# A change to a kernel

A Trainium2 kernel in raw Bass for eight cores. Each change is traced through the code before it is run; then its result is given, and at the end why.

## The inputs

From the reference program:

~~~python
kernel_name = 'mk_cond_seq_d4_seqx_r4_31fcd0'
~~~

The reference program's inputs, by name, type and shape, before any split over the cores:

~~~text
x: float32 [16, 256, 256]
cond_2048: float32 [16, 512]
mask_BxSx1_fk1: float32 [16, 256, 1]
mask_BxS_ff1: float32 [16, 256]
mask_BxS_ik0: int32 [16, 256]
L0_cond_ln_w: float32 [256]
L0_cond_ln_b: float32 [256]
L0_cond_Wq: float32 [256, 256]
L0_cond_bq: float32 [256]
L0_cond_Wk: float32 [256, 256]
L0_cond_bk: float32 [256]
L0_cond_Wv: float32 [256, 256]
L0_cond_bv: float32 [256]
L0_cond_W_emb: float32 [512, 512]
L0_cond_b_emb: float32 [512]
L0_cond_ln2_w: float32 [256]
L0_cond_ln2_b: float32 [256]
L0_cond_W_out: float32 [256, 256]
L0_cond_b_out: float32 [256]
L1_cond_norm_w: float32 [256]
L1_cond_norm_b: float32 [256]
L1_cond_q_w: float32 [256, 256]
L1_cond_q_b: float32 [256]
L1_cond_k_w: float32 [256, 256]
L1_cond_k_b: float32 [256]
L1_cond_v_w: float32 [256, 256]
L1_cond_v_b: float32 [256]
L1_cond_emb_w: float32 [512, 512]
L1_cond_emb_b: float32 [512]
L1_cond_sb_norm_w: float32 [256]
L1_cond_sb_norm_b: float32 [256]
L1_cond_out_w: float32 [256, 256]
L1_cond_out_b: float32 [256]
L2_cond_norm_scale: float32 [256]
L2_cond_norm_bias: float32 [256]
L2_cond_Wq: float32 [256, 256]
L2_cond_bq: float32 [256]
L2_cond_Wk: float32 [256, 256]
L2_cond_bk: float32 [256]
L2_cond_Wv: float32 [256, 256]
L2_cond_bv: float32 [256]
L2_cond_film_emb_W: float32 [512, 512]
L2_cond_film_emb_b: float32 [512]
L2_cond_film_norm_scale: float32 [256]
L2_cond_film_norm_bias: float32 [256]
L2_cond_film_out_W: float32 [256, 256]
L2_cond_film_out_b: float32 [256]
L3_cond_ln_g: float32 [256]
L3_cond_ln_b: float32 [256]
L3_cond_ada_w: float32 [768, 512]
L3_cond_ada_b: float32 [768]
L3_cond_in_proj_w: float32 [1024, 256]
L3_cond_conv_w: float32 [512, 4]
L3_cond_conv_b: float32 [512]
L3_cond_x_proj_w: float32 [96, 512]
L3_cond_dt_proj_w: float32 [512, 64]
L3_cond_dt_proj_b: float32 [512]
L3_cond_A_log: float32 [512, 16]
L3_cond_D_param: float32 [512]
L3_cond_out_proj_w: float32 [256, 512]
~~~

## The kernel

This version passes the check below. Parts that the changes do not touch are left out, as marked.

~~~python
from contextlib import ExitStack
import numpy as np
import concourse.bass as bass
from concourse import mybir
F32 = mybir.dt.float32
BF16 = mybir.dt.bfloat16
I32 = mybir.dt.int32
ALU = mybir.AluOpType
ACT = mybir.ActivationFunctionType
AX = mybir.AxisListType
P = 128
CORES = 8
B, T, D = 2, 256, 256
E = 512
TT = T // P
FT = D // P
KE = E // P
BT = B * T
EPS = 1e-5
LANES = range(B)
LINEAR_STEP = {0: 0, 2: 1}
HEADS = (8, 16, 16)
DI, N, RANK, TAPS = 2 * D, 16, 64, 4
MT = DI // P
# ... lines 25 to 27 left out
BLOCKS = BT // P
SH = HEADS[1]
DH = D // SH
HG = 4
GROUPS_OF_HEADS = SH // HG
HEAD_ROWS = P // HG
MAX_ROW, MASK_ROW = DH, DH + 1
PADDED = GROUPS_OF_HEADS * P
VW = 32
# ... lines 37 to 42 left out
ROWS = {0: ("bq", "bv", "b_out"), 1: ("bv", "b_out"), 2: ("bq", "bv", "b_out")}
class Signal:
    def __init__(self, sem, per=1):
        self.sem, self.per = sem, per
    def nth(self, step, n):
        return step * self.per + n
def wait(eng, signal, step, n=1):
    eng.wait_ge(signal.sem, signal.nth(step, n))
def k_tiles(dram):
    return dram.rearrange("(k p) n -> p k n", p=P)
def columns_of(vectors):
    at, views = 0, {}
# ... lines 55 to 58 left out
def stay_warm(pe, spare, ident, n):
    for _ in range(n):
        pe.matmul(spare[:, 0:P], ident[:], ident[:], start=True, stop=True)
class Persistent:
    def __init__(self, nc, ctx):
        def sb(name, shape, dt=F32):
            return ctx.enter_context(nc.sbuf_tensor(name, shape, dt))
        self.x = sb("x_rows", [P, B * TT, D])
        self.ident = sb("ident", [P, P])
        self.vectors = sb("vectors", [P, VECTOR_COLUMNS])
        self.col = columns_of(self.vectors)
# ... lines 70 to 74 left out
        self.gate = sb("gate", [P, B, D])
# ... lines 76 to 81 left out
        self.eps = sb("eps", [P, TT])
# ... lines 83 to 85 left out
def attention_layers(nc, a, keep):
    used = []
    with ExitStack() as ctx:
        def sb(name, shape, dt=F32):
            return ctx.enter_context(nc.sbuf_tensor(name, shape, dt))
# ... lines 91 to 97 left out
        x, ident, col = keep.x, keep.ident, keep.col
        w = [sb("w0", [P, FT, 4, D]), None, sb("w2", [P, FT, 4, D])]
        Q, K, V, OUT = range(4)
        w_pad, w_vo = sb("w1_padded", [P, FT, 2, PADDED]), sb("w1_vo", [P, FT, 2, D])
        row_store = [sb(f"row_vectors{l}", [P, len(ROWS[l]), D]) for l in range(3)]
        row = [{n: row_store[l][:, i, :] for i, n in enumerate(ROWS[l])} for l in range(3)]
# ... lines 104 to 115 left out
        gate_b = sb("gate_b", [P, D])
        emb_w = [sb(f"emb_w{l}", [P, KE, (3 if l == 3 else 2) * D]) for l in range(4)]
# ... lines 118 to 120 left out
        rows = lanes("rows", [P, TT, D])
        feats = lanes("feats", [P, FT, T])
# ... lines 123 to 127 left out
        q_rows = lanes("q_rows", [P, TT, D])
        q_max = lanes("q_max", [P, TT * max(HEADS)])
        q_rsum = lanes("q_rsum", [P, TT * max(HEADS)])
        q_feats = lanes("q_feats", [P, FT, T])
        v_rows = lanes("v_rows", [P, TT, D])
        v_bias = lanes("v_bias", [P, TT, D])
        att = lanes("att", [P, FT, P])
        y = lanes("y", [P, TT, D])
        mask_pad = lanes("mask_pad", [P, T])
        k_pad = lanes("k_pad", [P, GROUPS_OF_HEADS, T])
# ... lines 138 to 147 stand in the diff
        bank_b = [ctx.enter_context(nc.psum_tensor(f"bank_b_{p}", [P, 1024], F32)) for p in LANES]
# ... lines 149 to 161 stand in the diff
            return bank[:, 0:TT * D].rearrange("p (t f) -> p t f", t=TT)
        def by_group(bank):
# ... lines 164 to 169 stand in the diff
            return x[:, p * TT:(p + 1) * TT, :]
        x_in = [sem(f"x_in{p}") for p in LANES]
        vec_in, cond_in, mask_in = sem("vec_in"), sem("cond_in"), [sem(f"mask_in{l}") for l in range(3)]
# ... lines 173 to 175 left out
        gate_b_in = sem("gate_b_in")
        made, ident_made, filled, keep_made = sem("made"), sem("ident_made"), sem("filled"), sem("keep_made")
        eps_added = [sem(f"eps_added_{p}") for p in LANES]
        cond_ready, emb_rowed, emb_copied, emb_done, mod_step = (
            sem(n) for n in ("cond_ready", "emb_rowed", "emb_copied", "emb_done", "mod_step"))
        pad_made = signals("pad_made")
        gate_done, gate_ready, rate_step = (sem(n) for n in ("gate_done", "gate_ready", "rate_step"))
        N_FILLS = 3 * B
        x_stats, x_rstd, x_normed = signals("x_stats"), signals("x_rstd"), signals("x_normed")
        x_turned, feats_ready = signals("x_turned"), signals("feats_ready")
        v_done, v_read, v_ready = signals("v_done"), signals("v_read"), signals("v_ready")
        y_ready, y_stats, y_rstd, y_normed = signals("y_ready"), signals("y_stats"), signals("y_rstd"), signals("y_normed")
        h_turned, h_ready, out_done = signals("h_turned"), signals("h_ready"), signals("out_done")
        bias_kept = signals("bias_kept")
        bias_added, x_ready = signals("bias_added"), signals("x_ready")
        k_done, k_biased, k_masked, k_exp = signals("k_done"), signals("k_biased"), signals("k_masked"), signals("k_exp")
# ... lines 192 to 194 left out
        q_done, q_read, q_maxed = signals("q_done"), signals("q_read"), signals("q_maxed")
        q_shifted, q_exp = signals("q_shifted"), signals("q_exp")
        q_summed, q_inverted = signals("q_summed"), signals("q_inverted")
        q_turned, q_ready = signals("q_turned"), signals("q_ready")
        att_done, att_ready, y_done = signals("att_done"), signals("att_ready"), signals("y_done")
        key_done, key_ready, query_done, query_ready = (
            signals(n) for n in ("key_done", "key_ready", "query_done", "query_ready"))
        raw_done, max_ready = signals("raw_done"), signals("max_ready")
# ... lines 203 to 217 stand in the diff
            for m in range(FT):
                for k in range(FT):
                    last = pe.matmul(by_feat(bank)[:, m, :], weight[:, k, m * P:(m + 1) * P], source[:, k, :],
                                     start=(k == 0), stop=(k == FT - 1))
            last.then_inc(done.sem, 1)
        MOD_STEPS = 5
        def embed_rows(pe, l):
            pe.wait_ge(cond_ready, 1)
            pe.wait_ge(emb_in[l], 16)
            for k in range(KE):
                last = pe.matmul(emb_bank[l][k * HEAD_ROWS:(k + 1) * HEAD_ROWS, :], cond_wide[:, k, :],
                                 emb_w[l][:, k, 0:2 * D], start=True, stop=True)
            if l == 3:
                for k in range(KE):
                    last = pe.matmul(gate_bank[k * HEAD_ROWS:(k + 1) * HEAD_ROWS, 0:D], cond_wide[:, k, :],
                                     emb_w[l][:, k, 2 * D:3 * D], start=True, stop=True)
            last.then_inc(emb_rowed, 1)
        def embed_columns(pe, l):
            pe.wait_ge(emb_copied, l + 1)
            for m in range(2 * FT):
                last = pe.matmul(emb_ps[l][:, m, :], emb_rows[l][:, m * P:(m + 1) * P], pick[:], start=True, stop=True)
            last.then_inc(emb_done, 1)
        def embed_gate(pe):
            for b in LANES:
                last = pe.matmul(gate_ps[:, b, :], pick_wide[:, b, :], emb_rows[3][:, 2 * D:3 * D], start=True, stop=True)
            last.then_inc(gate_done, 1)
# ... lines 244 to 274 stand in the diff
                wait(pe, k_normed[p] if v_first else k_exp[p], 0 if v_first else i)
                for t in range(TT):
                    for f in range(FT):
                        last = pe.transpose(by_row(bank_b[p])[:, t, f * P:(f + 1) * P],
# ... lines 279 to 285 stand in the diff
                wait(pe, k_ready[p], i)
                for f in range(FT):
                    for t in range(TT):
                        last = pe.matmul(bank_a[p][:, f * P:(f + 1) * P], att_w[p][:, t, f * P:(f + 1) * P],
# ... lines 290 to 296 stand in the diff
                for t in range(TT):
                    for f in range(FT):
                        last = pe.matmul(by_row(bank_b[p])[:, t, f * P:(f + 1) * P], q_feats[p][:, f, t * P:(t + 1) * P],
                                         att[p][:, f, :], start=True, stop=True)
# ... lines 301 to 399 stand in the diff
                for f in range(FT):
                    last = act.activation(feats[p][:, f, :], by_feat(bank_a[p])[:, f, :], ACT.Identity,
                                          bias=col[f"ln_b{l}"][:, f:f + 1], scale=col[f"ln_w{l}"][:, f:f + 1])
                last.then_inc(feats_ready[p].sem, 1)
        def scalar_end(act, l):
            act.wait_ge(mod_step, MOD_STEPS * (l + 1))
# ... lines 406 to 412 stand in the diff
            i = LINEAR_STEP[l]
            for p in LANES:
                wait(act, k_masked[p], i)
                for f in range(FT):
                    last = act.activation(k_feats[p][:, f, :], k_feats[p][:, f, :], ACT.Exp, bias=k_negmax[p][:, f:f + 1],
# ... lines 418 to 422 left out
            act.activation(q_rows[0][:], q_rows[0][:], ACT.Exp).then_inc(q_exp[0].sem, 1)
            for p in LANES:
                wait(act, k_turned[p], i)
                act.activation(k_rows[p][:], by_row(bank_b[p]), ACT.Copy).then_inc(k_ready[p].sem, 1)
            wait(act, q_shifted[1], i)
            act.activation(q_rows[1][:], q_rows[1][:], ACT.Exp).then_inc(q_exp[1].sem, 1)
            for p in LANES:
                wait(act, q_turned[p], i)
                act.activation(q_feats[p][:], by_feat(upper(bank_b[p])), ACT.Copy).then_inc(q_ready[p].sem, 1)
        def copy_rows(act, l):
            act.wait_ge(emb_rowed, l + 1)
            last = act.activation(emb_rows[l][:, 0:2 * D], emb_bank[l], ACT.Copy)
            if l == 3:
                last = act.activation(emb_rows[l][:, 2 * D:3 * D], gate_bank[:, 0:D], ACT.Copy)
            last.then_inc(emb_copied, 1)
        def scalar_softmax(act):
# ... lines 439 to 465 stand in the diff
            dve.tensor_scalar(gain[l][:], emb[l][:, scale, :], 1.0, None, ALU.add).then_inc(mod_step, 1)
            dve.wait_ge(mod_step, n + 2)
            dve.tensor_tensor(keep.mod_scale[l][:], gain[l][:], col[f"mod_w{l}"].unsqueeze(2).broadcast_to([P, FT, B]),
                              ALU.mult).then_inc(mod_step, 1)
            dve.tensor_tensor(gain[l][:], gain[l][:], col[f"mod_b{l}"].unsqueeze(2).broadcast_to([P, FT, B]), ALU.mult)\
               .then_inc(mod_step, 1)
            dve.wait_ge(mod_step, n + 4)
            dve.tensor_tensor(keep.mod_shift[l][:], gain[l][:], emb[l][:, shift, :], ALU.add).then_inc(mod_step, 1)
        def row_stats(dve, p, source, done):
            for t in range(TT):
                dve.bn_stats(stats[p][:, t, :], source[:, t, :])
            dve.drain()
            for t in range(TT):
                last = dve.bn_aggr(mean_var[p][:, t, :], stats[p][:, t, :])
            last.then_inc(done.sem, 1)
        def row_norm(dve, p, l, source, rstd_done, done):
            wait(dve, rstd_done, l)
            for t in range(TT):
                last = dve.tensor_scalar(rows[p][:, t, :], source[:, t, :], mean_var[p][:, t, 0:1], rstd[p][:, t:t + 1],
                                         ALU.subtract, ALU.mult)
# ... lines 486 to 491 stand in the diff
                                   keep_row[l][:, p * TT:(p + 1) * TT].unsqueeze(2).broadcast_to([P, TT, D]), ALU.mult)\
                    .then_inc(bias_kept[p].sem, 1)
        def gpsimd_rstd(pool, l, after):
            for p in LANES:
                if after == "x":
                    row_rstd(pool, p, l, x_stats[p], x_rstd[p], 2 * l + 1)
                else:
                    row_rstd(pool, p, l, y_stats[p], y_rstd[p], 2 * l + 2)
        def row_rstd(pool, p, l, stats_done, done, nth):
            wait(pool, stats_done, l)
# ... lines 502 to 519 stand in the diff
                    row_norm(dve, p, l, y[p], y_rstd[p], y_normed[p])
            else:
                for p in LANES:
                    wait(dve, y_ready[p], l)
                    row_stats(dve, p, y[p], y_stats[p])
                for p in LANES:
# ... lines 526 to 542 stand in the diff
                    dve.tensor_scalar(mask_bias[p][:], key_mask[l][:, p, :], 1.0, 1e6, ALU.subtract, ALU.mult)\
                       .then_inc(mask_made[p].sem, 1)
                else:
                    dve.tensor_scalar(mask_bias[p][:], key_mask[l][:, p, :], 1.0, -1e30, ALU.is_equal, ALU.mult)\
                       .then_inc(mask_made[p].sem, 1)
            for p in LANES:
# ... lines 549 to 553 left out
                last.then_inc(k_biased[p].sem, 1)
                wait(dve, k_biased[p], i)
                dve.tensor_reduce(k_negmax[p][:], k_feats[p][:], AX.X, ALU.max, negate=True).then_inc(k_masked[p].sem, 1)
            for p in LANES:
                wait(dve, q_done[p], i)
                dve.tensor_tensor(q_rows[p][:], by_row(bank_a[p]), row[l]["bq"].unsqueeze(1).broadcast_to([P, TT, D]),
                                  ALU.add).then_inc(q_read[p].sem, 1)
# ... lines 561 to 575 left out
            for p in LANES:
                wait(dve, v_done[p], l)
# ... lines 578 to 583 left out
            for p in LANES:
                wait(dve, att_done[p], i)
                wait(dve, k_inverted[p], i)
                got = bank_a[p][:, 0:FT * P].rearrange("p (f e) -> p f e", e=P)
# ... lines 588 to 607 left out
        def pad_key_mask(dve):
            dve.wait_ge(mask_in[1], 16 * B)
            for p in LANES:
                dve.tensor_scalar(mask_pad[p][:], mask_pad[p][:], 1.0, 1e6, ALU.subtract, ALU.mult).then_inc(pad_made[p].sem, 1)
        def vector_softmax(dve):
            l = 1
            def keys(p):
# ... lines 615 to 662 stand in the diff
                              .broadcast_to([P, TT * SH, DH]), ALU.mult).then_inc(y_ready[p].sem, 1)
        with nc.Block() as block:
            @block.sync
            def _(sp):
                for p in LANES:
                    sp.dma_start(x_lane(p), a["x"][p].rearrange("(t p) d -> p t d", p=P)).then_inc(x_in[p], 16)
                for first in (Q, V):
# ... lines 670 to 672 left out
                sp.dma_start(emb_w[0][:], k_tiles(a["emb_w"][0])).then_inc(emb_in[0], 16)
                sp.dma_start(w_pad[:], a["w1_padded"].rearrange("(k p) m n -> p k m n", p=P)).then_inc(w_in[1], 16)
                sp.dma_start(w_vo[:], a["w1_vo"].rearrange("(k p) m n -> p k m n", p=P)).then_inc(w_in[1], 16)
                sp.dma_start(row_store[1][:], a["rows"][1].partition_broadcast(P)).then_inc(w_in[1], 16)
                for p in LANES:
                    sp.dma_start(mask_pad[p][:], a["mask"][1][p]).then_inc(mask_in[1], 16)
                for l in (1, 2, 3):
                    sp.dma_start(emb_w[l][:], k_tiles(a["emb_w"][l])).then_inc(emb_in[l], 16)
                sp.dma_start(gate_b[:], a["gate_b"].partition_broadcast(P)).then_inc(gate_b_in, 16)
# ... lines 682 to 686 left out
                sp.dma_start(row_store[2][:], a["rows"][2].partition_broadcast(P)).then_inc(w_in[2], 16)
# ... lines 688 to 690 left out
            def _(pool):
# ... lines 692 to 701 left out
                for j in range(KE):
                    pool.memset(cond_wide[:, j, B:HEAD_ROWS], 0.0).then_inc(filled, 1)
# ... lines 704 to 720 left out
                wait(pool, bias_kept[B - 1], 0)
# ... lines 722 to 735 left out
                pool.wait_ge(ident_made, 1)
                make(pool.tensor_tensor(keep.skip[:], ident[:].unsqueeze(1).broadcast_to([P, MT, P]),
                                        col["d"].unsqueeze(2).broadcast_to([P, MT, P]), ALU.mult))
# ... lines 739 to 746 stand in the diff
                pe.wait_ge(ident_made, 1)
                stay_warm(pe, upper(bank_b[0]), ident, 12)
                tensor_begin(pe, 0)
                pe.wait_ge(w0_in[0], 16)
# ... lines 751 to 763 stand in the diff
                tensor_end(pe, 2)
            @block.scalar
            def _(act):
                act.dma_start(keep.vectors[:], a["vectors"]).then_inc(vec_in, 16)
                act.dma_start(row_store[0][:], a["rows"][0].partition_broadcast(P)).then_inc(w_in[0], 16)
# ... lines 769 to 771 left out
                act.wait_ge(cond_in, 16)
                act.wait_ge(filled, KE)
                act.activation(cond_wide[:, :, 0:B], cond[:], ACT.Silu).then_inc(cond_ready, 1)
# ... lines 775 to 791 stand in the diff
                dve.tensor_scalar(keep.decay_rate[:], keep.decay_rate[:], -1.0, None, ALU.mult).then_inc(rate_step, 1)
# ... lines 793 to 799 stand in the diff
                dve.tensor_scalar(keep2[:], keep2_raw[:], 1.0, None, ALU.not_equal).then_inc(keep_made, 1)
# ... lines 801 to 807 stand in the diff
                for p in LANES:
                    wait(dve, x_ready[p], 2)
    nc.all_engine_barrier()
# ... lines 811 to 814 left out
PAIRS = N // 2
LAG = 2
TAIL = 4
def mamba(nc, a, keep, out):
# ... lines 819 to 822 left out
    with ExitStack() as ctx:
        def sb(name, shape, dt=F32):
            return ctx.enter_context(nc.sbuf_tensor(name, shape, dt))
        def ps(name, shape):
            return ctx.enter_context(nc.psum_tensor(name, shape, F32))
        def sem(name):
            return ctx.enter_context(nc.semaphore(name))
        col, ident, x = keep.col, keep.ident, keep.x
# ... lines 831 to 833 left out
        rows = [sb(f"m_rows_{p}", [P, TT, D]) for p in LANES]
        feats = sb("m_feats", [P, FT, BT])
# ... lines 836 to 855 left out
        def bank(i):
# ... lines 857 to 864 left out
        x_stats, x_rstd, x_normed = sem("m_x_stats"), sem("m_x_rstd"), sem("m_x_normed")
        eps_added, gated = sem("m_eps_added"), sem("gated")
        x_turned, feats_ready = sem("m_x_turned"), sem("m_feats_ready")
# ... lines 868 to 881 left out
        out_done, out_ready = sem("m_out_done"), sem("m_out_ready")
# ... lines 883 to 912 left out
        def see_part(eng, b, q):
            j, at = q - (MT - 1) * PAIRS, lane_columns(b)
            return eng.tensor_tensor(seen[q % NS][:, :, at], state[q % NH][:, :, at], c_rep[:, 2 * j:2 * j + 2, at], ALU.mult)
        with nc.Block() as block:
            @block.sync
            def _(sp):
# ... lines 919 to 928 left out
                sp.wait_ge(keep.stored, 16 * B)
            @block.gpsimd
            def _(pool):
                for b in LANES:
                    pool.wait_ge(x_stats, b + 1)
                    pool.tensor_tensor(rstd[b][:], mean_var[b][:, :, 1], keep.eps[:], ALU.add).then_inc(eps_added, 1)
                    pool.wait_ge(eps_added, b + 1)
                    pool.tensor_tensor(rstd[b][:], rstd[b][:], keep.minus_half[:], ALU.pow).then_inc(x_rstd, 1)
# ... lines 937 to 940 left out
                for b in LANES:
                    pool.tensor_tensor(keep.gated_out_w[:, b], keep.out_w[:],
                                       keep.gate[:, b, :].unsqueeze(1).broadcast_to([P, MT, D]), ALU.mult).then_inc(gated, 1)
# ... lines 944 to 966 left out
            def _(pe):
                def project_in(out_tile, e, done):
# ... lines 969 to 971 left out
                    last.then_inc(done, 1)
# ... lines 973 to 991 left out
                def make_inflow(m, i):
# ... lines 993 to 1000 left out
                    for k in range(BLOCKS):
                        for r in range(P // rows_each):
                            at = slice(r * rows_each, (r + 1) * rows_each)
                            tile = (fours if count == 4 else twos)[:, r * BT:(r + 1) * BT]
                            target = tile.rearrange("p (t k j) -> p t k j", k=BLOCKS, j=count)[:, :, k, :]
# ... lines 1006 to 1028 left out
                def turn_y_last(b):
                    m, target = MT - 1, lane_bank[b]
# ... lines 1031 to 1189 left out
            def _(dve):
# ... lines 1191 to 1236 left out
                def scan_part(b, n):
                    s, i, at = (MT - 1) * N + n, group_of(n), lane_columns(b)
# ... lines 1239 to 1286 left out
        keep = Persistent(nc, ctx)
        attention_layers(nc, a, keep)
        mamba(nc, a, keep, out)
def kernel(**inputs):
# ... lines 1291 to 1319 left out
    def padded_mask(m):
        rows = np.ones((len(m), HG, HEAD_ROWS, T), m.dtype)
# ... lines 1322 to 1326 left out
    vector.update(bk0=columns(layer[0]["bk"]), bk2=columns(layer[2]["bk"]), bq1=columns(pad_bias["bq"].reshape(-1)),
                  bk1=columns(pad_bias["bk"].reshape(-1)))
    vector.update(emb_b3=columns(ssm["ada_b"][0:2 * D]), mod_w3=columns(ssm["ln_g"]), mod_b3=columns(ssm["ln_b"]),
                  conv=ssm["conv_w"].reshape(MT, P, TAPS).transpose(1, 0, 2).reshape(P, MT * TAPS),
                  conv_b=columns(ssm["conv_b"]), dt_b=columns(ssm["dt_proj_b"]), d=columns(ssm["D_param"]),
                  a_log=ssm["A_log"].reshape(MT, P, N).transpose(1, 0, 2).reshape(P, MT * N))
# ... lines 1333 to 1339 left out
        "rows": [tensor(f"rows{l}", [np.stack([layer[l][n] for n in ROWS[l]])]) for l in range(3)],
# ... lines 1341 to 1344 left out
        "emb_w": [tensor(f"emb_w{l}", [layer[l]["emb_w"] if l < 3 else ssm["ada_w"].T]) for l in range(4)],
        "gate_b": tensor("gate_b", [ssm["ada_b"][2 * D:3 * D]]),
# ... lines 1347 to 1357 left out
~~~

## The check

Each version is built for the chip and then run in the instruction-level simulator with its race detector on. The run must end, and the outputs must be finite and agree with the reference within bounds. A version can fail by a data race, a semaphore race, a deadlock, NaN or inf, wrong values, a read of memory that it has not written, or a refusal by the build. The simulator fills memory that was never written with NaN and refuses most reads of bytes that still belong to an earlier tile.

## Change 1, to the kernel above

~~~diff
--- before.py
+++ after.py
@@ -138,10 +138,11 @@
         q_pad = lanes("q_pad", [P, GROUPS_OF_HEADS, T])
         negmax = lanes("negmax", [P, TT, GROUPS_OF_HEADS, P])
         flat = [t[:].rearrange(pattern) for t, pattern in
-                ((emb_w[0], "p k n -> p (k n)"), (w[0], "p k m n -> p (k m n)"), (emb_w[1], "p k n -> p (k n)"),
-                 (emb_w[2], "p k n -> p (k n)"))]
+                ((emb_w[0], "p k n -> p (k n)"), (w[0], "p k m n -> p (k m n)"), (emb_w[1], "p k n -> p (k n)"))]
+        warm = sb("warm", [P, TT])
         v_heads = lanes("v_heads", [P, TT, SH, VW])
-        probs = [flat[2 + j].rearrange("p (h s t) -> p h s t", h=HG, s=TT) for j in range(2)]
+        probs = [t[:, at:at + HG * T].rearrange("p (h s t) -> p h s t", h=HG // 2, s=TT)
+                 for t, at in ((flat[0], HG * T), (flat[1], HG * T), (flat[2], 0), (flat[2], HG * T))]
         y_heads = [flat[p][:, 0:HG * T].rearrange("p (g t) -> p g t", t=T) for p in LANES]
         y_rsum = lanes("y_rsum", [P, TT * SH])
         bank_a = [ctx.enter_context(nc.psum_tensor(f"bank_a_{p}", [P, 1024], F32)) for p in LANES]
@@ -149,13 +150,17 @@
         banks = [bank_a, bank_b]
         def upper(bank):
             return bank[:, 512:1024]
-        emb_bank = [upper(bank) for bank in (bank_b[1], bank_a[0], bank_b[0], bank_b[1])]
-        emb_ps = [upper(bank_b[1])[:, i * 2 * FT * B:(i + 1) * 2 * FT * B].rearrange("p (m b) -> p m b", b=B)
-                  for i in (0, 0, 1, 2)]
+        emb_bank = [upper(bank) for bank in (bank_b[1], bank_a[0], bank_b[1], bank_a[0])]
+        emb_ps = [upper(bank)[:, 0:2 * FT * B].rearrange("p (m b) -> p m b", b=B)
+                  for bank in (bank_b[1], bank_b[1], bank_a[0], bank_b[1])]
         gate_bank = upper(bank_a[1])
-        gate_ps = gate_bank.rearrange("p (b d) -> p b d", b=B)
-        score_bank = [(bank_a[p], bank_b[p]) for p in LANES]
-        head_bank = [bank_b[1], bank_a[1]]
+        gate_ps = upper(bank_b[0]).rearrange("p (b d) -> p b d", b=B)
+        key_slot, query_slot = [bank_a[p] for p in LANES], [bank_b[p] for p in LANES]
+        value_slot = [bank_a[1], upper(bank_a[1])]
+        raw_ring = [(bank_a[0], bank_b[0]), (bank_a[1], bank_b[1], bank_a[0])]
+        score_ring = (bank_b[0], bank_a[0], bank_a[1])
+        max_slot = [bank_b[0], bank_b[1]]
+        head_slot, turn_slot = bank_b[1], [bank_a[0], bank_b[1]]
         def by_feat(bank):
             return bank[:, 0:FT * T].rearrange("p (f t) -> p f t", f=FT)
         def by_row(bank):
@@ -164,6 +169,10 @@
             return bank[:].rearrange("p (g t) -> p g t", g=GROUPS_OF_HEADS)
         def by_pair(bank):
             return bank[:].rearrange("p (h s t) -> p h s t", h=HG // 2, s=TT)
+        h_turn = [[by_feat(bank_a[1]), by_feat(upper(bank_a[1]))] if l == 1 else [by_feat(bank_a[p]) for p in LANES]
+                  for l in range(3)]
+        h_out = [[by_row(bank_b[0]), by_row(upper(bank_b[0]))] if l == 1 else [by_row(bank_b[p]) for p in LANES]
+                 for l in range(3)]
         def by_head(rows_tile, heads):
             return rows_tile.rearrange("p t (h e) -> p (t h) e", h=heads)
         def x_lane(p):
@@ -203,15 +212,15 @@
         max_turned, query_shifted = signals("max_turned"), signals("query_shifted")
         scores_done, exp_ready, pv_done = signals("scores_done"), signals("exp_ready"), signals("pv_done")
         yh_ready, yh_turned, y_inverted = signals("yh_ready"), signals("yh_turned"), signals("y_inverted")
-        def turn_rows(pe, bank, source, done):
+        def turn_rows(pe, target, source, done):
             for f in range(FT):
                 for t in range(TT):
-                    last = pe.transpose(by_feat(bank)[:, f, t * P:(t + 1) * P], source[:, t, f * P:(f + 1) * P], ident[:])
+                    last = pe.transpose(target[:, f, t * P:(t + 1) * P], source[:, t, f * P:(f + 1) * P], ident[:])
             last.then_inc(done.sem, 1)
-        def project_rows(pe, bank, source, weight, done):
+        def project_rows(pe, target, source, weight, done):
             for t in range(TT):
                 for k in range(FT):
-                    last = pe.matmul(by_row(bank)[:, t, :], source[:, k, t * P:(t + 1) * P], weight[:, k, :],
+                    last = pe.matmul(target[:, t, :], source[:, k, t * P:(t + 1) * P], weight[:, k, :],
                                      start=(k == 0), stop=(k == FT - 1))
             last.then_inc(done.sem, 1)
         def project_feats(pe, bank, source, weight, done):
@@ -244,31 +253,33 @@
         def tensor_begin(pe, l):
             for p in LANES:
                 wait(pe, x_normed[p], l)
-                turn_rows(pe, bank_a[p], rows[p], x_turned[p])
+                turn_rows(pe, by_feat(bank_a[p]), rows[p], x_turned[p])
+        def turn_normed_y(pe, l, p):
+            wait(pe, y_normed[p], l)
+            turn_rows(pe, h_turn[l][p], rows[p], h_turned[p])
+        def project_h(pe, l, p):
+            wait(pe, h_ready[p], l)
+            project_rows(pe, h_out[l][p], feats[p], w_vo[:, :, 1, :] if l == 1 else w[l][:, :, OUT, :], out_done[p])
         def tensor_end(pe, l):
             for p in LANES:
-                if l == 1 and p == 1:
-                    stay_warm(pe, upper(bank_b[0]), ident, 14)
-                wait(pe, y_normed[p], l)
-                turn_rows(pe, bank_a[p], rows[p], h_turned[p])
-            if l < 2:
+                turn_normed_y(pe, l, p)
+            if l == 0:
                 stay_warm(pe, upper(bank_a[1]), ident, 4)
             for p in LANES:
-                wait(pe, h_ready[p], l)
-                project_rows(pe, bank_b[p], feats[p], w_vo[:, :, 1, :] if l == 1 else w[l][:, :, OUT, :], out_done[p])
+                project_h(pe, l, p)
         def tensor_linear(pe, l):
             i, v_first = LINEAR_STEP[l], l == 2
             for p in LANES:
                 wait(pe, feats_ready[p], l)
                 project_feats(pe, bank_b[p], feats[p], w[l][:, :, K, :], k_done[p])
             for p in LANES:
-                project_rows(pe, bank_a[p], feats[p], w[l][:, :, Q, :], q_done[p])
+                project_rows(pe, by_row(bank_a[p]), feats[p], w[l][:, :, Q, :], q_done[p])
             if l == 0:
                 pe.wait_ge(w0_in[1], 16)
             else:
-                pe.wait_ge(gate_ready, 1)
-            for p in LANES:
-                project_rows(pe, upper(bank_a[p]), feats[p], w[l][:, :, V, :], v_done[p])
+                pe.wait_ge(mod_step, 3 * MOD_STEPS)
+            for p in LANES:
+                project_rows(pe, by_row(upper(bank_a[p])), feats[p], w[l][:, :, V, :], v_done[p])
             if l == 0:
                 embed_rows(pe, 0)
             for p in LANES:
@@ -279,7 +290,7 @@
                                             k_feats[p][:, f, t * P:(t + 1) * P], ident[:])
                 last.then_inc(k_turned[p].sem, 1)
             wait(pe, q_exp[0], i)
-            turn_rows(pe, upper(bank_b[0]), q_rows[0], q_turned[0])
+            turn_rows(pe, by_feat(upper(bank_b[0])), q_rows[0], q_turned[0])
             att_w, att_x = (v_rows, k_rows) if v_first else (k_rows, v_rows)
             for p in LANES:
                 wait(pe, v_ready[p], l)
@@ -290,7 +301,7 @@
                                          att_x[p][:, t, f * P:(f + 1) * P], start=(t == 0), stop=(t == TT - 1))
                 last.then_inc(att_done[p].sem, 1)
             wait(pe, q_exp[1], i)
-            turn_rows(pe, upper(bank_b[1]), q_rows[1], q_turned[1])
+            turn_rows(pe, by_feat(upper(bank_b[1])), q_rows[1], q_turned[1])
             for p in LANES:
                 wait(pe, att_ready[p], i)
                 wait(pe, q_ready[p], i)
@@ -301,99 +312,116 @@
                 last.then_inc(y_done[p].sem, 1)
             if l == 0:
                 embed_columns(pe, 0)
-        def project_padded(pe, p, n, done):
-            bank = score_bank[p][n]
-            for g in range(GROUPS_OF_HEADS):
+            else:
+                embed_rows(pe, 3)
+                embed_columns(pe, 3)
+                embed_gate(pe)
+        PAIRS_OF_HEADS = SH // 2
+        def project_padded(pe, p, target, n, done, halves):
+            for g in range(2 * halves[0], 2 * halves[-1] + 2):
                 for k in range(FT):
-                    last = pe.matmul(by_group(bank)[:, g, :], w_pad[:, k, 1 - n, g * P:(g + 1) * P], feats[p][:, k, :],
+                    last = pe.matmul(by_group(target[p])[:, g, :], w_pad[:, k, 1 - n, g * P:(g + 1) * P], feats[p][:, k, :],
                                      start=(k == 0), stop=(k == FT - 1))
                 if g % 2 == 1:
                     last.then_inc(done[p].sem, 1)
         def head_rows(tile, j, g):
             return tile[j * HEAD_ROWS:(j + 1) * HEAD_ROWS, g, :]
-        def scores(pe, banks_of, left, right, g, done):
+        def scores(pe, slots, left, right, g, done):
             for half in range(TT):
                 for j in range(HG):
-                    last = pe.matmul(by_pair(banks_of[j // 2])[:, j % 2, half, :],
+                    last = pe.matmul(by_pair(slots[j // 2])[:, j % 2, half, :],
                                      head_rows(left, j, g)[:, half * P:(half + 1) * P], head_rows(right, j, g),
                                      start=True, stop=True)
             last.then_inc(done.sem, 1)
-        def raw_scores(pe, p, g, s):
-            scores(pe, score_bank[s], q_pad[p], k_pad[p], g, raw_done[p])
+        def raw_slot(p, u):
+            return raw_ring[p][u % len(raw_ring[p])]
+        def raw_scores(pe, p, g):
+            free = 2 * g + 2 - len(raw_ring[p])
+            if free > 0:
+                wait(pe, max_ready[p], 0, free)
+            scores(pe, [raw_slot(p, 2 * g + i) for i in range(2)], q_pad[p], k_pad[p], g, raw_done[p])
+        def score_unit(p, u):
+            return p * PAIRS_OF_HEADS + u
+        def key_scores(pe, p, g):
+            n = score_unit(p, 2 * g)
+            free = n + 2 - len(score_ring)
+            if free > PAIRS_OF_HEADS:
+                wait(pe, exp_ready[1], 0, free - PAIRS_OF_HEADS)
+            elif free > 0:
+                wait(pe, exp_ready[0], 0, free)
+            scores(pe, [score_ring[(n + i) % len(score_ring)] for i in range(2)], k_pad[p], q_pad[p], g, scores_done[p])
         def turn_max(pe, p):
-            wait(pe, max_ready[p], 0, 2 * GROUPS_OF_HEADS)
+            wait(pe, max_ready[p], 0, PAIRS_OF_HEADS)
             for g in range(GROUPS_OF_HEADS):
                 for half in range(TT):
-                    last = pe.transpose(by_group(bank_a[1])[:, g, half * P:(half + 1) * P], negmax[p][:, half, g, :], ident[:])
+                    last = pe.transpose(by_group(max_slot[p])[:, g, half * P:(half + 1) * P], negmax[p][:, half, g, :], ident[:])
             last.then_inc(max_turned[p].sem, 1)
         def weigh_values(pe, p, g):
+            wait(pe, exp_ready[p], 0, 2 * g + 2)
             for half in range(TT):
                 for j in range(HG):
-                    last = pe.matmul(head_bank[p][j * VW:(j + 1) * VW, g * T:(g + 1) * T], v_heads[p][:, half, g * HG + j, :],
-                                     probs[g % 2][:, j, half, :], start=(half == 0), stop=(half == TT - 1))
+                    last = pe.matmul(by_group(head_slot)[j * VW:(j + 1) * VW, g, :], v_heads[p][:, half, g * HG + j, :],
+                                     probs[score_unit(p, 2 * g + j // 2) % len(probs)][:, j % 2, half, :],
+                                     start=(half == 0), stop=(half == TT - 1))
             last.then_inc(pv_done[p].sem, 1)
-        def key_scores(pe, p, g):
-            if g == 0:
-                wait(pe, query_shifted[p], 0)
-            scores(pe, score_bank[0], k_pad[p], q_pad[p], g, scores_done[p])
         def turn_heads(pe, p):
             wait(pe, yh_ready[p], 0)
             for t in range(TT):
                 for g in range(SH // HG):
-                    last = pe.transpose(head_bank[p][:, (t * 4 + g) * P:(t * 4 + g + 1) * P],
+                    last = pe.transpose(turn_slot[p][:, (t * 4 + g) * P:(t * 4 + g + 1) * P],
                                         y_heads[p][:, g, t * P:(t + 1) * P], ident[:])
             last.then_inc(yh_turned[p].sem, 1)
         def tensor_softmax(pe):
             l = 1
             wait(pe, feats_ready[0], l)
-            project_padded(pe, 0, 0, key_done)
-            project_padded(pe, 0, 1, query_done)
-            for later in (1, 2, 3):
-                embed_columns(pe, later)
-            embed_gate(pe)
+            project_padded(pe, 0, key_slot, 0, key_done, (0, 1))
+            project_padded(pe, 0, query_slot, 1, query_done, (0, 1))
             wait(pe, feats_ready[1], l)
-            pe.wait_ge(gate_ready, 1)
-            project_padded(pe, 1, 0, key_done)
+            project_padded(pe, 1, key_slot, 0, key_done, (0,))
             wait(pe, key_ready[0], 0, GROUPS_OF_HEADS)
             wait(pe, query_ready[0], 0, GROUPS_OF_HEADS)
-            raw_scores(pe, 0, 0, 0)
-            pe.wait_ge(mod_step, 4 * MOD_STEPS)
-            project_padded(pe, 1, 1, query_done)
-            wait(pe, max_ready[0], 0, 2)
-            raw_scores(pe, 0, 1, 0)
+            raw_scores(pe, 0, 0)
+            project_padded(pe, 1, key_slot, 0, key_done, (1,))
+            pe.wait_ge(mod_step, 2 * MOD_STEPS)
+            project_padded(pe, 1, query_slot, 1, query_done, (0,))
+            raw_scores(pe, 0, 1)
+            project_padded(pe, 1, query_slot, 1, query_done, (1,))
+            raw_scores(pe, 0, 2)
             wait(pe, key_ready[1], 0, GROUPS_OF_HEADS)
-            project_rows(pe, bank_a[1], feats[0], w_vo[:, :, 0, :], v_done[0])
-            wait(pe, max_ready[0], 0, 4)
-            raw_scores(pe, 0, 2, 0)
-            project_rows(pe, upper(bank_a[1]), feats[1], w_vo[:, :, 0, :], v_done[1])
-            wait(pe, max_ready[0], 0, 6)
-            raw_scores(pe, 0, 3, 0)
+            for p in LANES:
+                project_rows(pe, by_row(value_slot[p]), feats[p], w_vo[:, :, 0, :], v_done[p])
+                if p == 0:
+                    raw_scores(pe, 0, 3)
             wait(pe, query_ready[1], 0, GROUPS_OF_HEADS)
             for p in LANES:
                 wait(pe, v_ready[p], l)
-            raw_scores(pe, 1, 0, 1)
-            wait(pe, max_ready[0], 0, 8)
-            raw_scores(pe, 1, 1, 0)
-            wait(pe, max_ready[1], 0, 2)
-            raw_scores(pe, 1, 2, 1)
-            wait(pe, max_ready[1], 0, 4)
-            raw_scores(pe, 1, 3, 0)
-            wait(pe, max_ready[1], 0, 6)
+            raw_scores(pe, 1, 0)
             turn_max(pe, 0)
-            wait(pe, max_ready[1], 0, 8)
+            for g in range(1, GROUPS_OF_HEADS):
+                raw_scores(pe, 1, g)
+            wait(pe, query_shifted[0], 0)
             key_scores(pe, 0, 0)
             turn_max(pe, 1)
             for p in LANES:
                 for g in range(GROUPS_OF_HEADS):
-                    wait(pe, exp_ready[p], 0, 2 * (g + 1))
                     if g + 1 < GROUPS_OF_HEADS:
                         key_scores(pe, p, g + 1)
-                    elif p + 1 < B:
-                        key_scores(pe, p + 1, 0)
+                    elif p == 0:
+                        key_scores(pe, 1, 0)
+                    if g == 0:
+                        if p == 0:
+                            wait(pe, query_shifted[1], 0)
+                        else:
+                            wait(pe, yh_ready[0], 0)
+                    if p == 1 and g + 1 == GROUPS_OF_HEADS:
+                        turn_heads(pe, 0)
                     weigh_values(pe, p, g)
-                    if p == 1 and g == 0:
-                        turn_heads(pe, 0)
             turn_heads(pe, 1)
+            for p in LANES:
+                turn_normed_y(pe, l, p)
+                project_h(pe, l, p)
+            embed_rows(pe, 2)
+            embed_columns(pe, 2)
         def scalar_begin(act, l):
             for p in LANES:
                 wait(act, x_turned[p], l)
@@ -406,7 +434,7 @@
             for p in LANES:
                 wait(act, h_turned[p], l)
                 for f in range(FT):
-                    last = act.activation(feats[p][:, f, :], by_feat(bank_a[p])[:, f, :], ACT.Silu,
+                    last = act.activation(feats[p][:, f, :], h_turn[l][p][:, f, :], ACT.Silu,
                                           bias=keep.mod_shift[l][:, f, p:p + 1], scale=keep.mod_scale[l][:, f, p:p + 1])
                 last.then_inc(h_ready[p].sem, 1)
         def scalar_linear(act, l):
@@ -439,27 +467,24 @@
             for p in LANES:
                 for g in range(GROUPS_OF_HEADS):
                     wait(act, query_done[p], 0, g // 2 + 1)
-                    act.activation(q_pad[p][:, g, :], by_group(score_bank[p][1])[:, g, :], ACT.Identity,
+                    act.activation(q_pad[p][:, g, :], by_group(query_slot[p])[:, g, :], ACT.Identity,
                                    bias=col["bq1"][:, g:g + 1]).then_inc(query_ready[p].sem, 1)
-            for p in LANES:
-                for g in range(GROUPS_OF_HEADS):
-                    wait(act, scores_done[p], 0, g + 1)
-                    if g >= 2:
-                        wait(act, pv_done[p], 0, g - 1)
-                    elif p > 0:
-                        wait(act, pv_done[p - 1], 0, g + 3)
-                    for i in range(2):
-                        act.activation(probs[g % 2][:, 2 * i:2 * i + 2], by_pair(score_bank[0][i]), ACT.Exp)\
-                           .then_inc(exp_ready[p].sem, 1)
-                    if g == 0 and p == 1:
-                        wait(act, pv_done[0], 0, GROUPS_OF_HEADS)
-                        act.activation(y_heads[0], by_group(head_bank[0]), ACT.Copy).then_inc(yh_ready[0].sem, 1)
-            wait(act, pv_done[1], 0, GROUPS_OF_HEADS)
-            act.activation(y_heads[1], by_group(head_bank[1]), ACT.Copy).then_inc(yh_ready[1].sem, 1)
+            act.activation(warm[:], keep.eps[:], ACT.Exp)
+            for p in LANES:
+                for u in range(PAIRS_OF_HEADS):
+                    n = score_unit(p, u)
+                    wait(act, scores_done[p], 0, u // 2 + 1)
+                    if n >= PAIRS_OF_HEADS + len(probs):
+                        wait(act, pv_done[1], 0, (u - len(probs)) // 2 + 1)
+                    elif n >= len(probs):
+                        wait(act, pv_done[0], 0, (n - len(probs)) // 2 + 1)
+                    act.activation(probs[n % len(probs)], by_pair(score_ring[n % len(score_ring)]), ACT.Exp)\
+                       .then_inc(exp_ready[p].sem, 1)
+            act.activation(warm[:], keep.eps[:], ACT.Silu)
         def modulate(dve, l):
             shift, scale = (slice(0, FT), slice(FT, 2 * FT)) if l == 3 else (slice(FT, 2 * FT), slice(0, FT))
             n = MOD_STEPS * l
-            dve.wait_ge(emb_done, 1 if l == 0 else 4)
+            dve.wait_ge(emb_done, l + 1)
             dve.tensor_tensor(emb[l][:], emb_ps[l], col[f"emb_b{l}"].unsqueeze(2).broadcast_to([P, 2 * FT, B]), ALU.add)\
                .then_inc(mod_step, 1)
             dve.wait_ge(mod_step, n + 1)
@@ -486,6 +511,10 @@
             last.then_inc(done.sem, 1)
         def gpsimd_bias(pool, l):
             for p in LANES:
+                if l == 1 and p == 0:
+                    wait(pool, key_ready[0], 0, 1)
+                elif l == 2 and p == 0:
+                    wait(pool, k_biased[0], 1)
                 if l > 0:
                     wait(pool, v_ready[p], l - 1)
                 pool.tensor_tensor(v_bias[p][:], row[l]["bv"].unsqueeze(1).broadcast_to([P, TT, D]),
@@ -502,18 +531,29 @@
             pool.tensor_tensor(rstd[p][:], mean_var[p][:, :, 1], keep.eps[:], ALU.add).then_inc(eps_added[p], 1)
             pool.wait_ge(eps_added[p], nth)
             pool.tensor_tensor(rstd[p][:], rstd[p][:], keep.minus_half[:], ALU.pow).then_inc(done.sem, 1)
-        def vector_begin(dve, l):
-            for p in LANES:
-                if l == 0:
-                    dve.wait_ge(x_in[p], 16)
-                else:
-                    wait(dve, x_ready[p], l - 1)
+        def x_norms(dve, l):
+            for p in LANES:
+                row_norm(dve, p, l, x_lane(p), x_rstd[p], x_normed[p])
+        def add_bias(dve, l):
+            for p in LANES:
+                dve.tensor_tensor(x_lane(p), x_lane(p), row[l]["b_out"].unsqueeze(1).broadcast_to([P, TT, D]), ALU.add)\
+                   .then_inc(bias_added[p].sem, 1)
+        def add_x(dve, l, p):
+            wait(dve, out_done[p], l)
+            wait(dve, bias_added[p], l)
+            dve.tensor_tensor(x_lane(p), h_out[l][p], x_lane(p), ALU.add).then_inc(x_ready[p].sem, 1)
+            if l < 2:
+                wait(dve, x_ready[p], l)
                 row_stats(dve, p, x_lane(p), x_stats[p])
-            for p in LANES:
-                row_norm(dve, p, l, x_lane(p), x_rstd[p], x_normed[p])
+        def vector_begin(dve):
+            for p in LANES:
+                dve.wait_ge(x_in[p], 16)
+                row_stats(dve, p, x_lane(p), x_stats[p])
+            x_norms(dve, 0)
         def vector_end(dve, l):
             if l == 1:
                 for p in LANES:
+                    copy_heads(dve, p)
                     divide_heads(dve, p)
                     wait(dve, y_ready[p], l)
                     row_stats(dve, p, y[p], y_stats[p])
@@ -526,17 +566,24 @@
                     row_norm(dve, p, l, y[p], y_rstd[p], y_normed[p])
             if l == 0:
                 modulate(dve, 0)
-            for p in LANES:
-                dve.tensor_tensor(x_lane(p), x_lane(p), row[l]["b_out"].unsqueeze(1).broadcast_to([P, TT, D]), ALU.add)\
-                   .then_inc(bias_added[p].sem, 1)
-            for p in LANES:
-                wait(dve, out_done[p], l)
-                wait(dve, bias_added[p], l)
-                dve.tensor_tensor(x_lane(p), by_row(bank_b[p]), x_lane(p), ALU.add).then_inc(x_ready[p].sem, 1)
+            if l == 2:
+                modulate(dve, 3)
+                dve.wait_ge(gate_done, 1)
+                dve.wait_ge(gate_b_in, 16)
+                dve.tensor_tensor(keep.gate[:], gate_ps, gate_b[:].unsqueeze(1).broadcast_to([P, B, D]), ALU.add)\
+                   .then_inc(gate_ready, 1)
+            if l != 1:
+                add_bias(dve, l)
+            add_x(dve, l, 0)
+            add_x(dve, l, 1)
+            if l < 2:
+                x_norms(dve, l + 1)
         def vector_linear(dve, l):
             i, v_first, heads = LINEAR_STEP[l], l == 2, HEADS[l]
             dh = D // heads
             n_q = TT * heads
+            if l == 2:
+                modulate(dve, 2)
             dve.wait_ge(mask_in[l], 16)
             for p in LANES:
                 if l == 0:
@@ -615,48 +662,46 @@
                 wait(dve, pad_made[p], 0)
                 for g in range(GROUPS_OF_HEADS):
                     wait(dve, key_done[p], 0, g // 2 + 1)
-                    dve.scalar_tensor_tensor(k_pad[p][:, g, :], by_group(score_bank[p][0])[:, g, :], col["bk1"][:, g:g + 1],
+                    dve.scalar_tensor_tensor(k_pad[p][:, g, :], by_group(key_slot[p])[:, g, :], col["bk1"][:, g:g + 1],
                                              mask_pad[p][:], ALU.add, ALU.add).then_inc(key_ready[p].sem, 1)
-            def maxima(p, g, s):
+            def maxima(p, g):
                 wait(dve, raw_done[p], 0, g + 1)
                 spots = negmax[p][:, :, g, :].rearrange("p s (j c) -> p j s c", c=HEAD_ROWS)[:, :, :, MAX_ROW]
                 for i in range(2):
-                    dve.tensor_reduce(spots[:, 2 * i:2 * i + 2, :], by_pair(score_bank[s][i]), AX.X, ALU.max, negate=True)\
+                    dve.tensor_reduce(spots[:, 2 * i:2 * i + 2, :], by_pair(raw_slot(p, 2 * g + i)), AX.X, ALU.max, negate=True)\
                        .then_inc(max_ready[p].sem, 1)
-            def values(p, bank):
+            def values(p):
                 wait(dve, v_done[p], l)
                 wait(dve, bias_kept[p], l)
                 for t in range(TT):
-                    last = dve.scalar_tensor_tensor(v_heads[p][:, t, :, 0:DH], by_row(bank)[:, t, :].rearrange("p (h e) -> p h e", e=DH),
+                    last = dve.scalar_tensor_tensor(v_heads[p][:, t, :, 0:DH], by_row(value_slot[p])[:, t, :].rearrange("p (h e) -> p h e", e=DH),
                                                     keep_row[l][:, p * TT + t:p * TT + t + 1],
                                                     v_bias[p][:, t, :].rearrange("p (h e) -> p h e", e=DH), ALU.mult, ALU.add)
                 last.then_inc(v_ready[p].sem, 1)
             def shift_query(p):
                 wait(dve, max_turned[p], 0)
-                dve.tensor_tensor(q_pad[p][:], by_group(bank_a[1]), q_pad[p][:], ALU.add).then_inc(query_shifted[p].sem, 1)
+                dve.tensor_tensor(q_pad[p][:], by_group(max_slot[p]), q_pad[p][:], ALU.add).then_inc(query_shifted[p].sem, 1)
+            modulate(dve, 1)
+            add_bias(dve, l)
             keys(0)
-            for later in (1, 2, 3):
-                modulate(dve, later)
-            dve.wait_ge(gate_done, 1)
-            dve.wait_ge(gate_b_in, 16)
-            dve.tensor_tensor(keep.gate[:], gate_ps, gate_b[:].unsqueeze(1).broadcast_to([P, B, D]), ALU.add)\
-               .then_inc(gate_ready, 1)
+            maxima(0, 0)
             keys(1)
-            maxima(0, 0, 0)
-            maxima(0, 1, 0)
-            values(0, bank_a[1])
-            maxima(0, 2, 0)
-            values(1, upper(bank_a[1]))
-            maxima(0, 3, 0)
-            maxima(1, 0, 1)
-            maxima(1, 1, 0)
-            maxima(1, 2, 1)
-            maxima(1, 3, 0)
-            for p in LANES:
-                shift_query(p)
+            maxima(0, 1)
+            maxima(0, 2)
+            values(0)
+            maxima(0, 3)
+            values(1)
+            maxima(1, 0)
+            shift_query(0)
+            for g in range(1, GROUPS_OF_HEADS):
+                maxima(1, g)
+            shift_query(1)
+        def copy_heads(dve, p):
+            wait(dve, pv_done[p], 0, GROUPS_OF_HEADS)
+            dve.tensor_copy(y_heads[p], by_group(head_slot)).then_inc(yh_ready[p].sem, 1)
         def divide_heads(dve, p):
             wait(dve, yh_turned[p], 0)
-            got = head_bank[p][:].rearrange("p (n e) -> p n e", e=VW)
+            got = turn_slot[p][:].rearrange("p (n e) -> p n e", e=VW)
             dve.reciprocal(y_rsum[p][:], got[:, :, DH:DH + 1].rearrange("p n e -> p (n e)")).then_inc(y_inverted[p].sem, 1)
             wait(dve, y_inverted[p], 0)
             dve.tensor_tensor(by_head(y[p][:], SH), got[:, :, 0:DH], y_rsum[p][:].unsqueeze(2)
@@ -739,8 +784,8 @@
                 gpsimd_rstd(pool, 1, "y")
                 pool.wait_ge(keep_made, 1)
                 pool.wait_ge(w_in[2], 16 * 2)
+                gpsimd_rstd(pool, 2, "x")
                 gpsimd_bias(pool, 2)
-                gpsimd_rstd(pool, 2, "x")
                 gpsimd_rstd(pool, 2, "y")
             @block.tensor
             def _(pe):
@@ -751,13 +796,12 @@
                 tensor_linear(pe, 0)
                 tensor_end(pe, 0)
                 pe.wait_ge(mod_step, MOD_STEPS)
-                for later in (1, 2, 3):
-                    embed_rows(pe, later)
+                embed_rows(pe, 1)
                 stay_warm(pe, bank_a[1], ident, 8)
+                embed_columns(pe, 1)
                 tensor_begin(pe, 1)
                 pe.wait_ge(w_in[1], 16 * 3)
                 tensor_softmax(pe)
-                tensor_end(pe, 1)
                 tensor_begin(pe, 2)
                 pe.wait_ge(w_in[2], 16 * 2)
                 tensor_linear(pe, 2)
@@ -775,17 +819,18 @@
                 act.activation(keep.decay_rate[:], col["a_log"], ACT.Exp).then_inc(rate_step, 1)
                 scalar_linear(act, 0)
                 scalar_end(act, 0)
-                for later in (1, 2, 3):
-                    copy_rows(act, later)
+                copy_rows(act, 1)
                 scalar_begin(act, 1)
                 scalar_softmax(act)
                 scalar_end(act, 1)
+                copy_rows(act, 2)
                 scalar_begin(act, 2)
                 scalar_linear(act, 2)
+                copy_rows(act, 3)
                 scalar_end(act, 2)
             @block.vector
             def _(dve):
-                vector_begin(dve, 0)
+                vector_begin(dve)
                 dve.wait_ge(vec_in, 16)
                 dve.wait_ge(w_in[0], 16)
                 dve.wait_ge(rate_step, 1)
@@ -793,7 +838,6 @@
                 dve.wait_ge(made, 15)
                 vector_linear(dve, 0)
                 vector_end(dve, 0)
-                vector_begin(dve, 1)
                 pad_key_mask(dve)
                 dve.wait_ge(w_in[1], 16 * 3)
                 dve.wait_ge(mask_in[2], 16 * 2)
@@ -801,7 +845,6 @@
                 dve.wait_ge(filled, KE + N_FILLS)
                 vector_softmax(dve)
                 vector_end(dve, 1)
-                vector_begin(dve, 2)
                 dve.wait_ge(w_in[2], 16 * 2)
                 vector_linear(dve, 2)
                 vector_end(dve, 2)
~~~

### Trace

1. The hunks, in the diff's order.
 - Buffers: `flat` drops `emb_w[2]`; `warm` is new; `probs` becomes four 1024-column buffers.
 - PSUM maps: `emb_bank`, `emb_ps` and `gate_ps` move; `key_slot`, `query_slot`, `value_slot`, `raw_ring`, `score_ring`, `max_slot`, `head_slot`, `turn_slot`, `h_turn`, `h_out` are new.
 - PE helpers take target views; `tensor_end` is split; `tensor_linear(2)` waits `mod_step` instead of `gate_ready` and ends with `embed_rows(3)`, `embed_columns(3)` and the gate.
 - Softmax PE: `project_padded` by halves, waits inside `raw_scores` and `key_scores`, a new order of calls.
 - ACT: exps by unit with `pv_done` waits; `y_heads` copies move to DVE.
 - DVE: `modulate` waits `emb_done` at `l + 1`; `add_bias`, `add_x`, `x_norms`; new softmax order.
 - Pool: two new waits in `gpsimd_bias`; `gpsimd_rstd(pool, 2, "x")` goes before `gpsimd_bias(pool, 2)`.
 - Blocks: the embeds are spread over the layers.

2. SBUF aliases. `emb_w[0]`, `w[0]` and `emb_w[1]` hold 4·512, 2·4·256 and 4·512 = 2048 columns each. `y_heads` take columns 0:1024 of the first two; `probs` take 1024:2048 of those two and both halves of the third. These are disjoint. `emb_w[2]` stays intact for the late `embed_rows(pe, 2)`. `warm` is TT = 2 floats per partition, 8 bytes.

3. Embedding for layer 1. `embed_rows(1)` writes upper a0 after `pe.wait_ge(mod_step, MOD_STEPS)`. `embed_columns(1)` writes upper b1, where `emb_ps[0]` was; that same wait means modulate(0) has read it. Query lane 1 later overwrites b1, behind `pe.wait_ge(mod_step, 2 * MOD_STEPS)`, which covers the read by `modulate(dve, 1)`. Nothing is open there.

4. Could Pool deadlock on its new waits? For l = 2, rstd "x" now comes first, and `k_biased[0]` comes from DVE before it needs `bias_kept`. For l = 1 the call order of bias and rstd "x" is in left-out lines, so nothing is concluded from it.

5. Lane 0 raw scores. `raw_ring[0]` is (a0, b0); `free = 2 * g + 2 - 2` gives 0, 2, 4, 6. Group 1 reuses a0 and b0 after two maxima, group 3 after six. DVE runs `keys(0)`, `maxima(0, 0)`, `keys(1)`, `maxima(0, 1)`; `keys(1)` needs `key_done[1]` = 2, which PE issues after `raw_scores(pe, 0, 0)` with no further wait. No cycle forms.

6. Values and lane 1 start. `value_slot` is the two halves of a1, written after `key_ready[1]` reaches 4. Both `v_ready` waits precede `raw_scores(pe, 1, 0)`, which puts unit 0 in a1 and unit 1 in b1; `query_ready[1]` = 4 frees b1. `turn_max(pe, 0)` waits `max_ready[0]` = 8 and writes b0, free by then.

7. Lane 1 raw ring, `(bank_a[1], bank_b[1], bank_a[0])`, `free = 2 * g - 1`.
 - g = 1: units 2, 3 in a0, a1, after `max_ready[1]` ≥ 1; unit 0 has been read. a0 is free from lane 0 by the wait for 8.
 - g = 2: units 4, 5 in b1, a0, after ≥ 3; units 1 and 2 have been read.
 - g = 3: units 6, 7 in a1, b1, after ≥ 5; units 3 and 4 have been read.
 Inside the ring each reuse is guarded. After g = 3 PE knows only that units 0 to 4 have been read; unit 5, in a0, is the sixth increment.

8. Who guards a0 when the key scores take over? PE's next lines are `wait(pe, query_shifted[0], 0)` and `key_scores(pe, 0, 0)`. There n = 0 and `free = 0 + 2 - 3 = -1`, so neither branch waits. The slots are `score_ring[0]` = b0 and `score_ring[1]` = a0. In `scores`, j = 2 and 3 write `by_pair(slots[1])`, the whole of a0 across the two halves.
 b0 was last used by `turn_max(pe, 0)`, read by `shift_query(0)`, and `query_shifted[0]` closes that. For a0 the reader is `maxima(1, 2)`, i = 1: `tensor_reduce` over `by_pair(raw_slot(1, 5))`.

9. Does `query_shifted[0]` cover that reader? DVE runs `maxima(1, 0)`, `shift_query(0)`, then `for g in range(1, GROUPS_OF_HEADS): maxima(1, g)`. The increment of `query_shifted[0]` therefore precedes the read of unit 5 and says nothing about it. The wait that would cover it, `wait(pe, max_ready[p], 0, PAIRS_OF_HEADS)` in `turn_max(pe, 1)`, stands after `key_scores(pe, 0, 0)`. The removed code had `wait(pe, max_ready[1], 0, 8)` before its `key_scores(pe, 0, 0)`; that wait is gone.
 Thus PE can have passed `max_ready[1]` = 5, issued eight matmuls of raw group 3 into a1 and b1, and then begun writing a0, while DVE's reduction of a0 is ordered only after increment 5. Speed of the two engines may separate them, but no semaphore does. The Trainium skill's PSUM page states that a TensorE write and a VectorE read of one bank and quadrant must be semaphore-guarded, and that the chip does not arbitrate.

10. Remaining softmax scores. For n ≥ 2 `key_scores` waits n − 1 exps: n = 2 needs `exp_ready[0]` ≥ 1 and writes a1 and b0. a1 held raw unit 6, covered by the `max_ready[1]` = 8 wait of `turn_max(pe, 1)` just before. Lane 1, n = 8, has free 7, so b0 from n = 6 has been read. Its last group, n = 14, has free 13, so `exp_ready[1]` ≥ 5: n = 12 has been read from b0, and a1 from n = 11 too.
 `probs` slot reuse: n = 4 waits `pv_done[0]` ≥ 1; n = 12 has u = 4 and waits `pv_done[1]` ≥ 1. Both match the groups that used the slot.

11. Heads. `weigh_values(pe, 0, 0)` writes b1 after `query_shifted[1]`; lane 1's waits `yh_ready[0]`. `turn_heads(pe, 0)` uses a0 after `exp_ready[1]` ≥ 6, which includes n = 13, its last score. `turn_heads(pe, 1)` follows `yh_ready[1]`. The layer 1 tail uses a1 halves and b0 halves after `exp_ready[1]` = 8.

12. Layer 2. `emb_ps[2]` in upper a0 is read before `mod_step` = 15, which PE awaits before writing V there. `embed_rows(3)` reuses upper a0 and upper a1 after `v_ready`; `gate_ps` in upper b0 follows `q_ready[0]`. These hold.

13. Weighing. The printed lines build, and no cycle of waits was found. The one fault is the unordered pair on bank_a[0]: the PE write of `key_scores(pe, 0, 0)` against the DVE read of raw unit 5. The ordering is missing on every schedule, so a race detector is expected to report it before any wrong value matters. The residual doubt is that the eight intervening matmuls may hide the overlap in time.

Verdict before the run: it fails with a data race (chance of passing: 8 in 100).

### Result

The version failed with a data race.

~~~text
PsumBankConflict: PSUM bank conflict (core 0): PE WRITE(bank_a_0) and the earlier DVE READ(bank_a_0) both use PSUM bank 0, partitions 0-31, and nothing orders them: the earlier instruction is DVE instruction #113 and engine PE is only synchronized with DVE instructions through #112.
Prior Instruction I-1195 : DVE TensorReduce out=[dt.float32@negmax_1_set+336:[[1024, 128], [32, 2], [512, 2]]] in=[dt.float32@bank_a_0_set:[[1024, 128], [256, 4], [1, 256]]] op=AluOpType.max axis=AxisListType.X negate=True  update:S[max_ready_1]++1
Current Instruction I-514 :  PE Matmult out=[dt.float32@bank_a_0_set:[[1024, 128], [1, 256]]] in=[dt.float32@q_pad_0_set+65536:[[1024, 32], [1, 256]], dt.float32@k_pad_0_set+65536:[[1024, 32], [1, 128]]] start_tensor_calc=True stop_tensor_calc=True tile_size=(32, 128) tile_position=(64, 0) 
~~~

## Trying a fix

Steps 8 and 9 found this. DVE #113 is the read of raw unit 5 (negmax_1+336, group 2, i = 1); #112 carries increment 5 of max_ready_1. PE I-514 is the j = 2 matmul of key_scores(pe, 0, 0). PE must await increment 6 first.

~~~diff
--- before.py
+++ after.py
@@ -401,4 +401,5 @@
                 raw_scores(pe, 1, g)
             wait(pe, query_shifted[0], 0)
+            wait(pe, max_ready[1], 0, 6)
             key_scores(pe, 0, 0)
             turn_max(pe, 1)
~~~

Increment 6 of max_ready[1] comes with the read of unit 5, the last raw unit in bank_a[0]. DVE can reach it, since raw group 2 of lane 1 and turn_max(pe, 0) are already issued, so no cycle arises. Increments 7 and 8 follow on the same engine. The other printed bank handovers recount as guarded; the remaining risk is a second fault, later in the run or in left-out lines, that this one hid. Chance of passing: 86 in 100.

The patched version passed the check.

The run confirms that increment 6 closes the reported pair and that no later fault shows in this check; the patched version was not run on a chip. The patch cures the fault and keeps the rings and the order of the calls. It also orders a little more than the pair: the `bank_b[0]` matmuls of `key_scores(pe, 0, 0)`, j = 0 and 1 of the first half, now also wait for the read of `bank_a[0]`.

## Why change 1 failed

The deciding rule is on the Trainium skill's PSUM page: a TensorE write and a VectorE read of one bank and quadrant need a semaphore between them. Before the change, PE waited for all eight maxima of lane 1 ahead of its first key scores.

That page measures such overlap as a collision with wrong data, so a chip is exposed whenever the two coincide; this kernel was not run on one.

The trace in hindsight. The forecast was right, by the right cause, and steps 7 to 9 decided it. Step 13's "eight intervening matmuls" is false: eight of raw group 3 plus the j = 0 and 1 matmuls of `key_scores(pe, 0, 0)` into b0 make ten before the first a0 write. The recounts in steps 2, 5, 7, 10 and 11 hold. Step 4 left the layer 1 order on Pool open because its lines are left out; the patched version, which differs from the failing one by the added wait alone, shows no deadlock in this check. The trace named no second fault, and the run showed none.

To carry over. When PSUM banks move to rings and waits move into helpers, find for the first write of each new ring the last reader of every bank it takes, and compare that reader's increment with the highest count the writer has waited for. A wait on another signal serves as well if that signal comes only after the read. Of that engine's own instructions, a signal from the same engine covers only what it issued before it.
